# A change to a kernel

A Trainium2 kernel in raw Bass. Each change is traced through the code before it is run; then its result is given, and at the end why.

## The inputs

The reference program's inputs, by name, type and shape:

~~~text
L0_attn_x: float32 [8, 2048, 512]
L0_attn_Wq: float32 [512, 512]
L0_attn_Wk: float32 [512, 512]
L0_attn_Wv: float32 [512, 512]
L0_attn_Wo: float32 [512, 512]
L0_attn_Wg: float32 [512, 512]
L0_attn_Wb: float32 [512, 16]
L0_attn_cq_w: float32 [512, 4]
L0_attn_cq_b: float32 [512]
L0_attn_ck_w: float32 [512, 4]
L0_attn_ck_b: float32 [512]
L0_attn_cv_w: float32 [512, 4]
L0_attn_cv_b: float32 [512]
L0_attn_nw: float32 [32]
L0_ffn_weight: float32 [512, 512]
L0_ffn_bias: float32 [512]
~~~

## The kernel

This version passes the check below. Parts that the changes do not touch are left out, as marked.

~~~python
from contextlib import ExitStack
import concourse.bass as bass
from concourse import mybir
F32 = mybir.dt.float32
U32 = mybir.dt.uint32
ALU = mybir.AluOpType
ACT = mybir.ActivationFunctionType
AX_X = mybir.AxisListType.X
P = 128
D = 512
C = 32
H4 = P // C
Q4 = D // P
G = 256
NC = G // C
NT = G // P
# ... lines 17 to 27 left out
    def __init__(self, sem, per, first_group=0):
        self.sem, self.per = sem, per
        self.credit = (SLACK + first_group) * per
    def after(self, group, n):
        k, c = group
        return k * (2 * self.per) + ((c + SLACK) * self.per + n)
def back(group, n):
    return (group[0], group[1] - n)
def parity(group):
    return group[1] % 2
def index(group):
    return group[0] * 2 + group[1]
def build(nc, x, Wq, Wk, Wv, Wo, Wg, Wb, cq_w, cq_b, ck_w, ck_b, cv_w, cv_b, nw, Wf, bias, out):
    groups = x.shape[0] * x.shape[1] // G
    with ExitStack() as ctx:
        def sb(name, shape, dt=F32):
            return ctx.enter_context(nc.sbuf_tensor(name, [P] + shape, dt))
        signals = []
        def signal(name, per, first_group=0):
            s = Signal(ctx.enter_context(nc.semaphore(name)), per, first_group)
            signals.append(s)
            return s
# ... lines 50 to 63 left out
        x_in = sb("x_in", [NT, D])
        x_n = sb("x_n", [NT, D])
        x_t = sb("x_t", [Q4, G])
        beta_tanh = sb("beta_tanh", [G])
        beta_tok = sb("beta_tok", [NC, C])
        beta = sb("beta", [Q4, NC])
# ... lines 70 to 96 left out
        gate = [sb(f"gate{p}", [Q4, G]) for p in range(2)]
# ... lines 98 to 102 left out
        o_gated = sb("o_gated", [Q4, G])
        x_res = sb("x_res", [NT, D])
        y_sb = sb("y_sb", [NT, D])
        x_1 = [sb(f"x_1{p}", [NT, D]) for p in range(2)]
        z_q = sb("z_q", [NT, D])
        step_q = sb("step_q", [NT, D])
        o_ch = step_q[:].rearrange("p s n -> p (s n)").rearrange("p (q c t) -> p q c t", q=Q4, c=NC)
        amax = sb("amax", [NT, D // C])
        scale_q = sb("scale_q", [NT, D // C])
        inv_scale = sb("inv_scale", [NT, D // C])
        x_d = sb("x_d", [NT, D])
        x_dt = sb("x_dt", [Q4, G])
        f_sb = sb("f_sb", [NT, D])
        norms = ["ln1", "lny", "ln2", "lnf"]
        bn = {n: sb("bn_" + n, [NT, 6]) for n in norms}
# ... lines 118 to 131 stand in the diff
        gram_full = signal("gram_full", 4)
        gate_full = signal("gate_full", 2)
        z_full = signal("z_full", NC, -1)
        u_full = signal("u_full", NC, -1)
        s_full = signal("s_full", NC, -1)
        o_full = signal("o_full", NC, -1)
        y_full = signal("y_full", 2, -2)
        dt_full = signal("dt_full", 2, -3)
        f_full = signal("f_full", 2, -3)
        xt_made = signal("xt_made", 2)
# ... lines 142 to 144 left out
        silu_made = signal("silu_made", 6)
        square_made = signal("square_made", 2)
        gate_made = signal("gate_made", 2)
# ... lines 148 to 156 left out
        vtok_made = signal("vtok_made", 1)
        inv_begun = signal("inv_begun", 1)
        inv_step = signal("inv_step", 2 * (C - 2))
        invt_made = signal("invt_made", 1)
        state_got = signal("state_got", 1, -1)
        state_put = signal("state_put", 1, -1)
# ... lines 163 to 174 stand in the diff
        weights_in = sem("weights_in")
        init_pool = sem("init_pool")
        init_dve = sem("init_dve")
        wq_chain = sem("wq_chain")
# ... lines 179 to 191 stand in the diff
        emptied = {"beta": (tanh_made, 0, 1)}
        for n in range(2):
            emptied[f"x{n}"] = (xt_made, 0, n + 1)
            emptied[f"d{n}"] = (dt_made, 3, n + 1)
            emptied[f"f{n}"] = (f_made, 3, n + 1)
            emptied[f"y{n}"] = (y_made, 2, n + 1)
            emptied[f"g{n}"] = (gate_made, 0, n + 1)
# ... lines 199 to 202 left out
        stage_of = {"x": "front", "b": "front", "k": "front", "q": "front", "v": "front",
                    "d": "last", "f": "last", "y": "tail", "g": "front"}
        def stage(name):
            return "front" if name.startswith("gram") else stage_of[name[0]]
        def bank_before(name, body, stages_by_body):
            n = order.index(name)
# ... lines 209 to 215 left out
        ALL = ("front", "back", "tail", "last")
        END = [("back", "tail", "last"), ("tail", "last"), ("last",)]
# ... lines 218 to 223 left out
        x_g = x.rearrange("b (t s p) d -> (b t) p s d", s=NT, p=P)
        out_g = out.rearrange("b (t s p) d -> (b t) p s d", s=NT, p=P)
# ... lines 226 to 228 left out
        def rows(view, group):
            g = index(group)
            n = g % BATCH * steps_t + g // BATCH
            return view[n] if isinstance(n, int) else view[bass.ds(n, 1)].rearrange("o p s d -> (o p) s d")
        def slot(group):
            g = index(group) + BATCH
# ... lines 235 to 240 left out
        def _(sp):
            for s in signals:
                if s.credit:
                    sp.sem_inc(s.sem, s.credit)
            sp.dma_start(x_in[:], rows(x_g, (0, 0))).then_inc(x_loaded.sem, 16)
            for name, w in zip("qkvg", (Wq, Wk, Wv, Wg)):
                sp.dma_start(w_proj[name][:], w.rearrange("(c p) n -> p c n", p=P)).then_inc(weights_in, 16)
            sp.dma_start(w_o[:], Wo.rearrange("(c p) n -> p c n", p=P)).then_inc(weights_in, 16)
            sp.dma_start(x_t[:].rearrange("p a b -> p (a b)")[:, 0:Q4 * 16].rearrange("p (c h) -> p c h", c=Q4),
                         Wb.rearrange("(c p) h -> p c h", p=P)).then_inc(weights_in, 16)
            for t, (w, b) in enumerate(((ck_w, ck_b), (cq_w, cq_b), (cv_w, cv_b))):
                sp.dma_start(conv_w[:, t], w.rearrange("(m p) j -> p m j", p=P)).then_inc(weights_in, 16)
                sp.dma_start(conv_b[:, t], b.rearrange("(m p) -> p m", p=P), allow_slow_non_contiguous=True).then_inc(weights_in, 16)
            for h in range(H4):
                sp.dma_start(nw_col[C * h:C * h + C], nw.rearrange("(p o) -> p o", o=1)).then_inc(weights_in, 16)
            sp.dma_start(bias_row[:], bias.rearrange("(o n) -> o n", o=1).broadcast_to([P, D])).then_inc(weights_in, 16)
            sp.dma_start(x_d[:], Wf[0:G].rearrange("(s p) n -> p s n", p=P)).then_inc(weights_in, 16)
            sp.wait_ge(wt_full, 2)
# ... lines 259 to 265 stand in the diff
                sp.dma_start(x_res[:], rows(x_g, g)).then_inc(res_loaded.sem, 16)
            def store(g):
                sp.wait_ge(out_made.sem, out_made.after(g, 2))
                sp.dma_start(rows(out_g, g), f_sb[:]).then_inc(stored.sem, 16)
            for n in range(4):
# ... lines 271 to 275 left out
            with sp.Fori(2, groups // 2 - 1) as k:
# ... lines 277 to 286 left out
            sp.wait_ge(stored.sem, stored.after((0, groups - 1), 16))
        @block.tensor
        def _(pe):
            pe.wait_ge(init_pool, init_pool_steps)
            for half in range(2):
                pe.wait_ge(wq_chain, 10 * (half + 1))
                if half:
                    pe.wait_ge(wt_moved, NT * half)
                for s in range(NT):
# ... lines 296 to 299 left out
            pe.wait_ge(init_dve, 1)
            pe.wait_ge(wt_moved, 2 * NT)
            def open_bank(name, body, by_body):
                s, value = bank_before(name, body, by_body)
                pe.wait_ge(s.sem, value)
# ... lines 305 to 311 stand in the diff
            def project_beta(g, body, by_body):
                b = open_bank("beta", body, by_body)
                pe.wait_ge(xt_made.sem, xt_made.after(g, 2))
                for kc in range(Q4):
                    last = pe.matmul(b[:, 0:G], w_b[:, kc], x_t[:, kc], start=(kc == 0), stop=(kc == Q4 - 1))
                last.then_inc(beta_full.sem, 1)
            def project(name, half, part, g, body, by_body, full):
                b = bank[bank_no[f"{name}{half}"]]
                if part == 0:
                    open_bank(f"{name}{half}", body, by_body)
                col = P * (2 * half + part)
                for kc in range(Q4):
                    last = pe.matmul(b[:, G * part:G * part + G], w_proj[name][:, kc, col:col + P], x_t[:, kc],
                                     start=(kc == 0), stop=(kc == Q4 - 1))
                if part == 1:
# ... lines 327 to 333 stand in the diff
                        r = slice(C * h, C * h + C)
                        last = pe.matmul(b[r, c], kq[parity(g)][r, 0, q, C * c:C * c + C],
                                         kq[parity(g)][r, :, q, C * c:C * c + C], start=True, stop=True)
                last.then_inc(gram_full.sem, 1)
            def tiles(dst, lhs, rhs_of, first=None, stop=True):
                for q in range(Q4):
                    for h in range(H4):
                        r = slice(C * h, C * h + C)
                        start = True if first is None else (first and q == 0)
                        last = pe.matmul(dst[r, C * q:C * q + C], lhs(r, q), rhs_of(r, q), start=start, stop=stop,
                                         skip_group_check=first is not None)
                return last
            def read_state(g, c):
# ... lines 347 to 350 left out
                pe.sem_inc(held, 1)
                key, st = kq[parity(g)], state[c % 2]
                tiles(chain_ps, lambda r, q: key[r, 0, q, C * c:C * c + C], lambda r, q: st[r, q]).then_inc(z_full.sem, 1)
                pe.wait_ge(o_made.sem, o_made.after(g, c - 1))
                pe.sem_inc(held, 1)
                tiles(o_ps[c % 2], lambda r, q: key[r, 1, q, C * c:C * c + C], lambda r, q: st[r, q], first=True, stop=False)
            def solve(g, c):
# ... lines 358 to 360 left out
                pe.sem_inc(held, 1)
                tiles(chain_ps, lambda r, q: inv_t[r, q * NC + c], lambda r, q: rhs[r, q]).then_inc(u_full.sem, 1)
            def update(g, c):
                pe.wait_ge(u_made.sem, u_made.after(g, c + 1))
                pe.sem_inc(held, 1)
                p = parity(g)
                tiles(chain_ps, lambda r, q: k_tok[p][r, q, c], lambda r, q: u_sb[r, q]).then_inc(s_full.sem, 1)
                tiles(o_ps[c % 2], lambda r, q: p_t[p][r, q, c], lambda r, q: u_sb[r, q], first=False).then_inc(o_full.sem, 1)
            def project_out(g, n, kcs, body, by_body):
# ... lines 370 to 376 stand in the diff
                    last.then_inc(y_full.sem, 1)
            def turn_d(g, n, body, by_body):
                b = open_bank(f"d{n}", body, by_body)
                pe.wait_ge(quant_made.sem, quant_made.after(g, 10))
                for kc in range(Q4):
# ... lines 382 to 392 left out
            def body(i, stages, by_body):
                g0, g1, g2, g3 = (back(i, n) for n in range(4))
                for c in range(NC):
                    for n, step in enumerate((read_state, solve, update)):
                        if "back" in stages:
                            step(g1, c)
                        for item in plan[3 * c + n].split():
# ... lines 400 to 403 left out
                            if name == "beta":
# ... lines 405 to 409 left out
                            elif name[0] == "d":
                                turn_d(g3, int(name[1]), i, by_body)
                            elif name[0] == "f":
                                linear(g3, int(name[1]), kcs, i, by_body)
                            elif name[0] == "y":
                                project_out(g2, int(name[1]), kcs, i, by_body)
# ... lines 416 to 420 left out
        def _(act):
            for half in range(2):
                for s in range(NT):
                    act.wait_ge(wt_full, NT * half + s + 1)
                    act.activation(w_f[:, :, P * (NT * half + s):P * (NT * half + s) + P],
# ... lines 426 to 430 left out
            def move_x(g, n):
                act.wait_ge(gate_full.sem, gate_full.after(back(g, 1), 2))
                act.wait_ge(xt_full.sem, xt_full.after(g, n + 1))
                act.activation(x_t[:, :, P * n:P * n + P],
                               bank[bank_no[f"x{n}"]][:].rearrange("p (c t) -> p c t", c=Q4), ACT.Copy).then_inc(xt_made.sem, 1)
            def beta_half_tanh(g):
                act.wait_ge(beta_full.sem, beta_full.after(g, 1))
                act.wait_ge(scales_made.sem, scales_made.after(back(g, 1), 1))
                act.activation(beta_tanh[:], bank[bank_no["beta"]][:, 0:G], ACT.Tanh, scale=0.5).then_inc(tanh_made.sem, 1)
# ... lines 440 to 444 left out
            def first_tap(g, item):
                t, half = item // 2, item % 2
                name = "kqv"[t] + str(half)
                b = bank[bank_no[name]][:].rearrange("p (m t) -> p m t", m=2)
                act.wait_ge(proj_full.sem, proj_full.after(g, item + 1))
                act.wait_ge(conv_made.sem, conv_made.after(g, 6 * (item - 1)))
                act.activation(raw[item % 2][:, :, TAPS - 1:TAPS - 1 + G], b, ACT.Copy).then_inc(raw_made.sem, 1)
                act.wait_ge(silu_made.sem, silu_made.after(g, item - 1))
                for m in range(2):
                    ch = 2 * half + m
                    act.activation(acc[item % 2][:, m], b[:, m], ACT.Identity, scale=conv_w[:, t, ch, TAPS - 1:TAPS],
                                   bias=conv_b[:, t, ch:ch + 1]).then_inc(tap_made.sem, 1)
            def silu(g, item):
                t, half = item // 2, item % 2
                act.wait_ge(conv_made.sem, conv_made.after(g, 6 * (item + 1)))
                if item == 0:
                    act.wait_ge(o_full.sem, o_full.after(back(g, 2), NC))
                if item == 4:
                    act.wait_ge(vtok_made.sem, vtok_made.after(back(g, 1), 1))
                dst = v_ch[:, 2 * half:2 * half + 2] if t == 2 else kq[parity(g)][:, t, 2 * half:2 * half + 2]
                act.activation(dst, acc[item % 2][:], ACT.Silu).then_inc(silu_made.sem, 1)
            def square_of(g, t):
                act.wait_ge(silu_made.sem, silu_made.after(g, 2 * t + 2))
                if t == 0:
                    act.wait_ge(o_stat.sem, o_stat.after(back(g, 2), 1))
                else:
# ... lines 471 to 477 stand in the diff
            def move_o(g, c):
                if c == 0:
                    act.wait_ge(o_norm.sem, o_norm.after(back(g, 2), 2))
                act.wait_ge(o_full.sem, o_full.after(g, c + 1))
                act.activation(o_tok[parity(g)][:, c], o_ps[c % 2][:, 0:P].rearrange("p (q v) -> p q v", q=Q4), ACT.Copy).then_inc(o_made.sem, 1)
            def square_o(g):
                act.wait_ge(o_made.sem, o_made.after(g, NC))
                act.wait_ge(scales_made.sem, scales_made.after(last_front(back(g, -1)), 7))
                act.activation(square[:].rearrange("p a b v -> p (a b v)"),
                               o_tok[parity(g)][:].rearrange("p c q v -> p (c q v)"), ACT.Square).then_inc(osq_made.sem, 1)
            def move_y(g, n):
# ... lines 489 to 494 stand in the diff
                if front:
                    move_x(g0, 0)
                    move_x(g0, 1)
# ... lines 498 to 505 stand in the diff
                    first_tap(g0, 1)
# ... lines 507 to 549 stand in the diff
        @block.vector
        def _(dve):
            for t in (inv_t, k_tok[1], p_t[1], kq[1], a_v[1], neg_b[1], state_all, hist, o_tok[0], o_tok[1], gate[0], gate[1],
                      x_res, x_1[0], x_1[1], z_q, w_b):
                dve.memset(t[:], 0.0)
# ... lines 555 to 563 left out
            dve.tensor_scalar(w_o[:], w_o[:], nw_col[:], None, ALU.mult)
            def per_block(view):
                return view[:, :, None].broadcast_to([P, view.shape[1], C])
            def quantise(src):
                blocks = "p s (b e) -> p (s b) e"
                flat = "p s b -> p (s b)"
                t, st = z_q[:].rearrange("p s n -> p (s n)"), step_q[:].rearrange("p s n -> p (s n)")
                steps = (
                    lambda: dve.tensor_reduce(amax[:].rearrange(flat), src[:].rearrange(blocks, e=C), AX_X, ALU.max,
                                              apply_absolute_value=True),
                    lambda: dve.tensor_scalar(scale_q[:], amax[:], 1.0 / FP6_MAX, EPS_MX, ALU.mult, ALU.max),
                    lambda: dve.reciprocal(inv_scale[:], scale_q[:]),
                    lambda: dve.tensor_tensor(z_q[:].rearrange(blocks, e=C), src[:].rearrange(blocks, e=C),
                                              per_block(inv_scale[:].rearrange(flat)), ALU.mult),
                    lambda: dve.tensor_scalar(st.bitcast(U32), t.bitcast(U32), 0x7F800000, None, ALU.bitwise_and),
                    lambda: dve.tensor_scalar(st, st, 1.0, None, ALU.max),
                    lambda: dve.scalar_tensor_tensor(t, st, -2.0 ** -23, t, ALU.mult, ALU.add),
                    lambda: dve.scalar_tensor_tensor(t, st, ROUND, t, ALU.mult, ALU.add),
                    lambda: dve.scalar_tensor_tensor(t, st, -ROUND, t, ALU.mult, ALU.add),
                    lambda: dve.tensor_tensor(x_d[:].rearrange(blocks, e=C), z_q[:].rearrange(blocks, e=C),
                                              per_block(scale_q[:].rearrange(flat)), ALU.mult),
                )
                return steps
            for half in range(2):
                dve.wait_ge(weights_in, 16 * (n_weight_dmas + half))
                for n, step in enumerate(quantise(x_d)):
                    if n or half:
                        dve.wait_ge(wq_chain, 10 * half + n)
                    step().then_inc(wq_chain, 1)
            dve.drain().then_inc(prepared, 1)
            def norm_stats(name, g, n, src, ready):
# ... lines 595 to 621 stand in the diff
                ms = slice(2 * half, 2 * half + 2)
                kept = hist[:, slot(g), t, ms]
                kept = kept.rearrange("p o m j -> p (o m) j")
                dve.wait_ge(conv_made.sem, conv_made.after(g, 6 * (item - 1)))
                dve.tensor_scalar(r[:, :, 0:TAPS - 1], kept, 1.0, None, ALU.mult).then_inc(hist_moved.sem, 1)
                dve.wait_ge(raw_made.sem, raw_made.after(g, item + 1))
                dve.wait_ge(hist_moved.sem, hist_moved.after(g, 2 * item + 1))
                dve.tensor_scalar(kept, r[:, :, G:G + TAPS - 1], 1.0, None, ALU.mult).then_inc(hist_moved.sem, 1)
                dve.wait_ge(tap_made.sem, tap_made.after(g, 2 * item + 2))
                for j in range(TAPS - 1):
                    for m in range(2):
                        if j:
                            dve.wait_ge(conv_made.sem, conv_made.after(g, 6 * item + 2 * (j - 1) + m + 1))
                        dve.scalar_tensor_tensor(a[:, m], r[:, m, j:j + G], conv_w[:, t, 2 * half + m, j:j + 1], a[:, m],
                                                 ALU.mult, ALU.add).then_inc(conv_made.sem, 1)
            def make_beta(g):
# ... lines 638 to 642 left out
                dve.tensor_scalar(beta[:].rearrange("p q c -> p c q"), beta_tok[:, :, 0:Q4], 0.5, 0.5,
                                  ALU.mult, ALU.add).then_inc(s.sem, 1)
            def key_scales(g):
                s = scales_made
                dve.wait_ge(square_made.sem, square_made.after(g, 1))
                dve.tensor_reduce(ssk[:].rearrange("p q c -> p (q c)"), square[:].rearrange("p q c t -> p (q c) t"), AX_X,
                                  ALU.add, apply_transpose=True).then_inc(s.sem, 1)
                dve.wait_ge(s.sem, s.after(g, 3))
                dve.tensor_scalar(ssk_eps[:], ssk[:], EPS_L2, None, ALU.add).then_inc(s.sem, 1)
                dve.wait_ge(s.sem, s.after(g, 4))
                dve.reciprocal(rk2[:], ssk_eps[:]).then_inc(s.sem, 1)
                dve.wait_ge(s.sem, s.after(g, 5))
                dve.scalar_tensor_tensor(neg_b[parity(g)][:], beta[:], -1.0, rk2[:], ALU.mult, ALU.mult).then_inc(s.sem, 1)
            def query_term(g):
# ... lines 657 to 661 left out
                dve.tensor_scalar(q_term[parity(g)][:].rearrange("p c q -> p q c"), ssq[:], EPS_RMS * C,
                                  EPS_RMS * C * EPS_L2, ALU.mult, ALU.add).then_inc(s.sem, 1)
            def take_gram(g, q):
                b = bank[bank_no[f"gram{q}"]][:].rearrange("p (c a i) -> p c a i", c=NC, a=2)
                dve.wait_ge(gram_full.sem, gram_full.after(g, q + 1))
                dve.wait_ge(scales_made.sem, scales_made.after(g, 6))
                dve.wait_ge(inv_begun.sem, inv_begun.after(back(g, 1), 1))
                dve.tensor_tensor(neg_b_gram[:, NC * q:NC * q + NC], b[:, :, 0], per_block(neg_b[parity(g)][:, q]),
                                  ALU.mult).then_inc(gram_made.sem, 1)
                dve.wait_ge(o_full.sem, o_full.after(back(g, 2), NC))
                dve.tensor_tensor(p_t[parity(g)][:, q], b[:, :, 1], mask_incl[:, None, :].broadcast_to([P, NC, C]),
                                  ALU.mult).then_inc(gram_made.sem, 1)
            def turn_keys(g):
                dve.wait_ge(silu_made.sem, silu_made.after(g, 2))
                dve.wait_ge(s_full.sem, s_full.after(back(g, 2), NC))
                dve.transpose(k_tok[parity(g)][:].rearrange("p q c t -> p (q c t)"),
                              kq[parity(g)][:, 0].rearrange("p q t -> p (q t)")).then_inc(ktok_made.sem, 1)
            def turn_values(g):
                dve.wait_ge(silu_made.sem, silu_made.after(g, 6))
                dve.wait_ge(kscale_made.sem, kscale_made.after(back(g, 1), 3))
                dve.wait_ge(o_stat.sem, o_stat.after(back(g, 2), 3))
# ... lines 683 to 689 left out
            def eliminate(g, j):
# ... lines 691 to 697 left out
                dve.tensor_tensor(o, inv[:, j + 1:, j:j + 1].broadcast_to([P, n, j]),
                                  inv[:, j:j + 1, 0:j].broadcast_to([P, n, j]), ALU.mult).then_inc(s.sem, 1)
# ... lines 700 to 705 left out
            def get_state(g):
                dve.wait_ge(state_put.sem, state_put.after(back(g, 1), 1))
                dve.tensor_scalar(state[0][:], state_all[:, slot(g)].rearrange("p o q v -> p (o q) v"), 1.0, None, ALU.mult).then_inc(state_got.sem, 1)
            def put_state(g):
                dve.wait_ge(state_made.sem, state_made.after(g, NC))
                dve.tensor_scalar(state_all[:, slot(g)].rearrange("p o q v -> p (o q) v"), state[0][:], 1.0, None, ALU.mult).then_inc(state_put.sem, 1)
            def make_rhs(g, c):
                p, s = parity(g), rhs_made
                dve.wait_ge(z_full.sem, z_full.after(g, c + 1))
                dve.wait_ge(s.sem, s.after(g, 2 * c))
                dve.tensor_tensor(z_scaled[:], chain_ps[:, 0:P].rearrange("p (q v) -> p q v", q=Q4), per_block(neg_b[p][:, :, c]),
                                  ALU.mult).then_inc(s.sem, 1)
# ... lines 718 to 734 left out
            def o_variance(g):
                s = o_stat
# ... lines 737 to 740 left out
                dve.wait_ge(o_norm.sem, o_norm.after(back(g, 1), 1))
                dve.scalar_tensor_tensor(o_var[:], o_mean[:], 1.0 / C, q_term[parity(g)][:], ALU.mult, ALU.add)\
                   .then_inc(s.sem, 1)
            def turn_o(g):
                s = o_stat
# ... lines 746 to 758 stand in the diff
                for n in range(NT):
                    norm_stats("ln2", g, n, x_1[parity(g)], (x1_made.sem, x1_made.after(g, n + 1)))
            def quantise_part(g, part):
                s = quant_made
# ... lines 763 to 771 stand in the diff
                        dve.wait_ge(dt_full.sem, dt_full.after(back(g, 1), 2))
                    steps[n]().then_inc(s.sem, 1)
            def add_bias(g, n):
                dve.wait_ge(stored.sem, stored.after(back(g, 1), 16))
# ... lines 776 to 838 stand in the diff
                    for n, step in enumerate((make_rhs, make_u, make_state)):
                        if rec:
                            step(g1, c)
                        if end:
                            last_part(3 * c + n)
                        if tail:
                            tail_part(3 * c + n)
                        if front:
# ... lines 847 to 849 left out
                if front:
# ... lines 851 to 853 left out
        def _(pool):
# ... lines 855 to 866 left out
            pool.wait_ge(init_pool, init_pool_steps)
            pool.wait_ge(init_dve, 1)
            def make_rstd(name, g):
                s = rstd_made[name]
                pool.wait_ge(norm_made[name].sem, norm_made[name].after(g, 4))
# ... lines 872 to 878 stand in the diff
                pool.tensor_tensor(rk[:].rearrange("p q c -> p (q c)"), ssk_eps[:].rearrange("p q c -> p (q c)"),
                                   minus_half[:], ALU.pow).then_inc(s.sem, 1)
                pool.wait_ge(s.sem, s.after(g, 1))
                pool.tensor_tensor(a_scale[:], beta[:], rk[:], ALU.mult).then_inc(s.sem, 1)
            def blocks_times(dst, src, scale):
                return pool.tensor_tensor(dst.rearrange("p a b e -> p (a b) e"), src.rearrange("p a b e -> p (a b) e"),
                                          scale.rearrange("p a b -> p (a b)")[:, :, None].broadcast_to([P, Q4 * NC, C]), ALU.mult)
            def scale_values(g):
                s = kscale_made
                pool.wait_ge(s.sem, s.after(g, 2))
                pool.wait_ge(vtok_made.sem, vtok_made.after(g, 1))
                pool.wait_ge(rhs_made.sem, rhs_made.after(back(g, 2), 2 * NC))
                blocks_times(a_v[parity(g)][:], v_tok[:], a_scale[:]).then_inc(s.sem, 1)
            def mask_gram(g, q):
                pool.wait_ge(gram_made.sem, gram_made.after(g, 2 * q + 1))
                m = neg_b_gram[:, NC * q:NC * q + NC]
                pool.tensor_tensor(m, m, mask_rows[:, None, :].broadcast_to([P, NC, C]), ALU.mult).then_inc(gram_masked.sem, 1)
            def scale_o(g):
                s = o_norm
                pool.wait_ge(o_stat.sem, o_stat.after(g, 2))
                pool.tensor_tensor(o_rstd[:].rearrange("p c q -> p (c q)"), o_var[:].rearrange("p c q -> p (c q)"),
                                   minus_half[:], ALU.pow).then_inc(s.sem, 1)
                pool.wait_ge(s.sem, s.after(g, 1))
# ... lines 902 to 916 stand in the diff
                g0, g1, g2, g3 = (back(i, n) for n in range(4))
# ... lines 918 to 938 stand in the diff
            bodies(pool, body)
_INS = ['L0_attn_x', 'L0_attn_Wq', 'L0_attn_Wk', 'L0_attn_Wv', 'L0_attn_Wo', 'L0_attn_Wg', 'L0_attn_Wb', 'L0_attn_cq_w',
        'L0_attn_cq_b', 'L0_attn_ck_w', 'L0_attn_ck_b', 'L0_attn_cv_w', 'L0_attn_cv_b', 'L0_attn_nw', 'L0_ffn_weight',
        'L0_ffn_bias']
def kernel(**inputs):
# ... lines 944 to 958 left out
~~~

## The check

Each version is built for the chip and then run in the instruction-level simulator with its race detector on. The run must end, and the outputs must be finite and agree with the reference within bounds. A version can fail by a data race, a semaphore race, a deadlock, NaN or inf, wrong values, a read of memory that it has not written, or a refusal by the build. The simulator fills memory that was never written with NaN and refuses most reads of bytes that still belong to an earlier tile. The race detector takes semaphore waits and drains, with what follows from them, as order. Queue order serves between TensorE's matmuls and transposes, except in the row-tile case below; on another engine it does not order a compute instruction's write after an earlier compute instruction's read, whatever the distance. It also counts as data races, when nothing orders them, two engines on one PSUM bank and 32-partition quadrant, reads included; two matmuls from different row tiles of one tiling mode into one bank and quadrant; and two Pool instructions in which different Q7 cores both read or both write the same 16 partitions, the cores being counted from each operand's start partition. A wait on an engine's compute instruction covers its earlier compute instructions. Most reads of SBUF or PSUM bytes last written under another tensor's name are refused, padding included.

## Change 1, to the kernel above

~~~diff
--- before.py
+++ after.py
@@ -118,14 +118,16 @@
         mv = {n: sb("mv_" + n, [NT, 2]) for n in norms}
         ve = {n: sb("ve_" + n, [NT]) for n in norms}
         rstd = {n: sb("rstd_" + n, [NT]) for n in norms}
+        shift = {n: sb("shift_" + n, [NT]) for n in norms}
         bank = [ctx.enter_context(nc.psum_tensor(f"bank{b}", [P, D], F32)) for b in range(BANKS)]
         chain_ps = ctx.enter_context(nc.psum_tensor("chain_ps", [P, D], F32))
         o_ps = [ctx.enter_context(nc.psum_tensor(f"o_ps{p}", [P, D], F32)) for p in range(2)]
         x_loaded = signal("x_loaded", 16)
         res_loaded = signal("res_loaded", 16)
         stored = signal("stored", 16)
-        norm_made = {n: signal("norm_" + n, 6, f) for n, f in zip(norms, (0, -2, -2, -3))}
-        rstd_made = {n: signal("rstd_" + n, 2, f) for n, f in zip(norms, (0, -2, -2, -3))}
+        norm_made = {n: signal("norm_" + n, 4, f) for n, f in zip(norms, (0, -2, -2, -3))}
+        rstd_made = {n: signal("rstd_" + n, 4, f) for n, f in zip(norms, (0, -2, -2, -3))}
+        normed = {n: signal("normed_" + n, 2, f) for n, f in zip(norms, (0, -2, -2, -3))}
         xt_full = signal("xt_full", 2)
         beta_full = signal("beta_full", 1)
         proj_full = signal("proj_full", 6)
@@ -163,12 +165,13 @@
         rhs_made = signal("rhs_made", 2 * NC, -1)
         u_made = signal("u_made", NC, -1)
         state_made = signal("state_made", NC, -1)
-        o_stat = signal("o_stat", 4, -2)
+        o_stat = signal("o_stat", 3, -2)
         quant_made = signal("quant_made", 10, -3)
         f_made = signal("f_made", 2, -3)
         kscale_made = signal("kscale_made", 3)
         gram_masked = signal("gram_masked", Q4)
         o_norm = signal("o_norm", 2, -2)
+        gated = signal("gated", 1, -2)
         x1_made = signal("x1_made", 2, -2)
         out_made = signal("out_made", 2, -3)
         held = sem("held")
@@ -179,13 +182,13 @@
         wt_full = sem("wt_full")
         wt_moved = sem("wt_moved")
         prepared = sem("prepared")
-        plan = ("x0 x1", "beta k0.0", "k0.1",
-                "k1.0 k1.1", "q0.0", "q0.1 d0 d1",
-                "q1.0", "q1.1 y0.0", "y0.1 y1.0",
-                "y1.1 v0.0", "v0.1", "gram0",
+        plan = ("x0 x1", "k0.0", "k0.1 beta",
+                "k1.0 k1.1", "q0.0", "q0.1 q1.0",
+                "q1.1", "d0 d1 v0.0", "gram0",
                 "gram1", "gram2", "gram3",
-                "v1.0", "v1.1 f0.0", "f0.1",
-                "f1.0", "f1.1 g0.0", "g0.1",
+                "v0.1", "y0.0 y0.1", "y1.0",
+                "y1.1 v1.0", "v1.1", "f0.0 f0.1",
+                "f1.0", "f1.1", "g0.0 g0.1",
                 "g1.0", "g1.1", "")
         order = list(dict.fromkeys(item.split(".")[0] for slot_items in plan for item in slot_items.split()))
         bank_no = {name: n % BANKS for n, name in enumerate(order)}
@@ -259,7 +262,7 @@
             sp.dma_start(x_d[:], Wf[G:2 * G].rearrange("(s p) n -> p s n", p=P)).then_inc(weights_in, 16)
             sp.wait_ge(init_dve, 1)
             def load_next(i):
-                sp.wait_ge(norm_made["ln1"].sem, norm_made["ln1"].after(i, 6))
+                sp.wait_ge(normed["ln1"].sem, normed["ln1"].after(i, 2))
                 sp.dma_start(x_in[:], rows(x_g, (i[0], i[1] + 1))).then_inc(x_loaded.sem, 16)
             def load_residual(g):
                 sp.wait_ge(x1_made.sem, x1_made.after(back(g, 1), 2))
@@ -305,7 +308,7 @@
                 return bank[bank_no[name]]
             def turn_x(g, n, body, by_body):
                 b = open_bank(f"x{n}", body, by_body)
-                pe.wait_ge(norm_made["ln1"].sem, norm_made["ln1"].after(g, 5 + n))
+                pe.wait_ge(normed["ln1"].sem, normed["ln1"].after(g, n + 1))
                 for kc in range(Q4):
                     last = pe.transpose(b[:, P * kc:P * kc + P], x_n[:, n, P * kc:P * kc + P], ident[:])
                 last.then_inc(xt_full.sem, 1)
@@ -327,7 +330,7 @@
                     last.then_inc(full.sem, 1)
             def gram(q, g, body, by_body):
                 b = open_bank(f"gram{q}", body, by_body)[:].rearrange("p (c a i) -> p c a i", c=NC, a=2)
-                pe.wait_ge(silu_made.sem, silu_made.after(g, 4))
+                pe.wait_ge(silu_made.sem, silu_made.after(g, 3 + q // 2))
                 pe.sem_inc(held, 1)
                 for c in range(NC):
                     for h in range(H4):
@@ -370,7 +373,7 @@
                 b = bank[bank_no[f"y{n}"]]
                 if kcs[0] == 0:
                     open_bank(f"y{n}", body, by_body)
-                    pe.wait_ge(o_stat.sem, o_stat.after(g, 4))
+                    pe.wait_ge(gated.sem, gated.after(g, 1))
                 for kc in kcs:
                     last = pe.matmul(b[:], o_gated[:, kc, P * n:P * n + P], w_o[:, kc], start=(kc == 0), stop=(kc == Q4 - 1))
                 if kcs[-1] == Q4 - 1:
@@ -471,7 +474,7 @@
                     act.wait_ge(scales_made.sem, scales_made.after(g, 3))
                 act.activation(square[:].rearrange("p q c t -> p q (c t)"), kq[parity(g)][:, t], ACT.Square).then_inc(square_made.sem, 1)
             def gate_silu(g, half):
-                act.wait_ge(o_stat.sem, o_stat.after(back(g, 2), 4))
+                act.wait_ge(gated.sem, gated.after(back(g, 2), 1))
                 act.wait_ge(gate_full.sem, gate_full.after(g, half + 1))
                 act.activation(gate[parity(g)][:, 2 * half:2 * half + 2],
                                bank[bank_no[f"g{half}"]][:].rearrange("p (m t) -> p m t", m=2), ACT.Silu).then_inc(gate_made.sem, 1)
@@ -489,6 +492,18 @@
                 act.wait_ge(x1_made.sem, x1_made.after(back(g, 1), n + 1))
                 act.wait_ge(y_full.sem, y_full.after(g, n + 1))
                 act.activation(y_sb[:, n], bank[bank_no[f"y{n}"]][:], ACT.Copy).then_inc(y_made.sem, 1)
+            def norm_rows(name, g, dst, src):
+                act.wait_ge(rstd_made[name].sem, rstd_made[name].after(g, 4))
+                for n in range(NT):
+                    act.activation(dst[:, n], src[:, n], ACT.Identity, scale=rstd[name][:, n:n + 1],
+                                   bias=shift[name][:, n:n + 1]).then_inc(normed[name].sem, 1)
+            def norm_x(g):
+                act.wait_ge(xt_full.sem, xt_full.after(back(g, 1), 2))
+                norm_rows("ln1", g, x_n, x_in)
+            def norm_x1(g):
+                act.wait_ge(quant_made.sem, quant_made.after(back(g, 1), 10))
+                norm_rows("ln2", g, z_q, x_1[parity(g)])
+            norm_x((0, 0))
             def body(i, stages, by_body):
                 g0, g1, g2, g3 = (back(i, n) for n in range(4))
                 front, rec, tail, end = (s in stages for s in ALL)
@@ -498,8 +513,8 @@
                 if tail:
                     square_o(g2)
                 if front:
+                    first_tap(g0, 0)
                     beta_half_tanh(g0)
-                    first_tap(g0, 0)
                 if rec:
                     move_o(g1, 0)
                 if front:
@@ -507,43 +522,50 @@
                     silu(g0, 0)
                 if rec:
                     move_o(g1, 1)
+                if front:
+                    first_tap(g0, 2)
+                    silu(g0, 1)
+                    square_of(g0, 0)
+                    first_tap(g0, 3)
+                    silu(g0, 2)
                 if end:
                     move_d(g3, 0)
                     move_d(g3, 1)
-                if front:
-                    first_tap(g0, 2)
-                    silu(g0, 1)
-                    first_tap(g0, 3)
-                    square_of(g0, 0)
-                    silu(g0, 2)
                 if rec:
                     move_o(g1, 2)
-                if tail:
-                    move_y(g2, 0)
                 if front:
                     silu(g0, 3)
-                if tail:
-                    move_y(g2, 1)
-                if front:
-                    first_tap(g0, 4)
                     square_of(g0, 1)
                 if rec:
                     move_o(g1, 3)
                 if front:
-                    silu(g0, 4)
+                    first_tap(g0, 4)
+                if tail:
+                    move_y(g2, 0)
                 if rec:
                     move_o(g1, 4)
+                if tail:
+                    move_y(g2, 1)
                 if front:
                     first_tap(g0, 5)
+                    silu(g0, 4)
+                    norm_x(back(g0, -1))
+                if tail:
+                    norm_rows("lny", g2, y_sb, y_sb)
                 if rec:
                     move_o(g1, 5)
                 if front:
                     silu(g0, 5)
-                    gate_silu(g0, 0)
                 if rec:
                     move_o(g1, 6)
                 if front:
+                    gate_silu(g0, 0)
+                if tail:
+                    norm_x1(g2)
+                if front:
                     gate_silu(g0, 1)
+                if end:
+                    norm_rows("lnf", g3, f_sb, f_sb)
                 if rec:
                     move_o(g1, 7)
             bodies(act, body)
@@ -595,27 +617,13 @@
                 s = norm_made[name]
                 dve.wait_ge(*ready)
                 if n == 0:
-                    dve.wait_ge(s.sem, s.after(back(g, 1), 6))
-                    dve.wait_ge(rstd_made[name].sem, rstd_made[name].after(back(g, 1), 1))
+                    dve.wait_ge(rstd_made[name].sem, rstd_made[name].after(back(g, 1), 4))
                 dve.bn_stats(bn[name][:, n], src[:, n]).then_inc(s.sem, 1)
                 dve.wait_ge(s.sem, s.after(g, 2 * n + 1))
                 dve.sem_inc(held, 1)
                 dve.bn_aggr(mv[name][:, n], bn[name][:, n]).then_inc(s.sem, 1)
-            def normalise(name, g, n, dst, src):
-                s = norm_made[name]
-                if name == "ln2":
-                    dve.wait_ge(quant_made.sem, quant_made.after(back(g, 1), 10))
-                dve.wait_ge(s.sem, s.after(g, 4))
-                dve.wait_ge(rstd_made[name].sem, rstd_made[name].after(g, 2))
-                dve.tensor_scalar(dst[:, n], src[:, n], mv[name][:, n, 0:1], rstd[name][:, n:n + 1],
-                                  ALU.subtract, ALU.mult).then_inc(s.sem, 1)
-            def norm_x_stats(g):
-                for n in range(NT):
-                    norm_stats("ln1", g, n, x_in, (x_loaded.sem, x_loaded.after(g, 16)))
-            def norm_x(g):
-                dve.wait_ge(xt_full.sem, xt_full.after(back(g, 1), 2))
-                for n in range(NT):
-                    normalise("ln1", g, n, x_n, x_in)
+            def norm_x_stats(g, n):
+                norm_stats("ln1", g, n, x_in, (x_loaded.sem, x_loaded.after(g, 16)))
             def convolve(g, item):
                 t, half = item // 2, item % 2
                 r, a = raw[item % 2], acc[item % 2]
@@ -746,13 +754,6 @@
                 dve.wait_ge(o_norm.sem, o_norm.after(g, 2))
                 dve.wait_ge(quant_made.sem, quant_made.after(back(g, 1), 9))
                 dve.transpose(o_ch.rearrange("p q c t -> p c q t"), o_scaled).then_inc(s.sem, 1)
-            def gate_o(g):
-                s = o_stat
-                dve.wait_ge(s.sem, s.after(g, 3))
-                dve.wait_ge(gate_made.sem, gate_made.after(g, 2))
-                dve.wait_ge(y_full.sem, y_full.after(back(g, 1), 2))
-                dve.tensor_tensor(o_gated[:], o_ch.rearrange("p q c t -> p q (c t)"), gate[parity(g)][:], ALU.mult)\
-                   .then_inc(s.sem, 1)
             def norm_y_stats(g, n):
                 norm_stats("lny", g, n, y_sb, (y_made.sem, y_made.after(g, n + 1)))
             def norm_x1_stats(g):
@@ -763,9 +764,9 @@
                 steps = quantise(z_q)
                 for n in part:
                     if n == 4:
-                        dve.wait_ge(o_stat.sem, o_stat.after(g, 4))
+                        dve.wait_ge(gated.sem, gated.after(g, 1))
                     if n == 0:
-                        dve.wait_ge(norm_made["ln2"].sem, norm_made["ln2"].after(g, 6))
+                        dve.wait_ge(normed["ln2"].sem, normed["ln2"].after(g, 2))
                     else:
                         dve.wait_ge(s.sem, s.after(g, n))
                     if n == 9:
@@ -776,63 +777,48 @@
                 dve.wait_ge(f_full.sem, f_full.after(g, n + 1))
                 dve.tensor_tensor(f_sb[:, n], bank[bank_no[f"f{n}"]][:], bias_row[:], ALU.add).then_inc(f_made.sem, 1)
                 norm_stats("lnf", g, n, f_sb, (f_made.sem, f_made.after(g, n + 1)))
-            norm_x_stats((0, 0))
-            norm_x((0, 0))
+            for n in range(NT):
+                norm_x_stats((0, 0), n)
             def body(i, stages, by_body):
                 g0, g1, g2, g3 = (back(i, n) for n in range(4))
                 front, rec, tail, end = (s in stages for s in ALL)
                 def front_part(n):
+                    if n in (3, 5, 6, 8, 14, 17):
+                        convolve(g0, (3, 5, 6, 8, 14, 17).index(n))
                     if n == 4:
                         make_beta(g0)
-                        norm_x_stats(back(g0, -1))
-                    if n in (5, 7, 8, 9):
-                        convolve(g0, {5: 0, 7: 1, 8: 2, 9: 3}[n])
+                    if n in (7, 12):
+                        norm_x_stats(back(g0, -1), (n - 7) // 5)
                     if n == 9:
+                        key_scales(g0)
+                    if 9 <= n < 13:
+                        take_gram(g0, n - 9)
+                    if n == 10:
                         turn_keys(g0)
-                    if n == 10:
-                        key_scales(g0)
-                    if n in (11, 12, 13, 14):
-                        take_gram(g0, n - 11)
                     if n == 12:
                         query_term(g0)
-                    if n == 14:
-                        convolve(g0, 4)
-                    if n == 15:
+                    if n == 13:
                         begin_inverse(g0)
-                    if n == 17:
-                        convolve(g0, 5)
                     if n == 19:
                         turn_values(g0)
-                    if n == 20:
-                        norm_x(back(g0, -1))
-                    eliminated = {15: 1, 16: 4, 17: 6, 18: 10, 19: 12, 20: 15, 21: 20, 22: 26, 23: C - 1}
-                    if n in eliminated:
-                        for j in range(eliminated.get(n - 1, 1), eliminated[n]):
+                    eliminated = (1, 4, 8, 10, 13, 15, 17, 19, 21, 24, 28, C - 1)
+                    if n > 12:
+                        for j in range(eliminated[n - 13], eliminated[n - 12]):
                             eliminate(g0, j)
                 def tail_part(n):
-                    if n == 3:
+                    if n == 4:
                         o_variance(g2)
-                    if n == 6:
+                    if n == 7:
                         turn_o(g2)
-                        gate_o(g2)
-                    if n in (10, 11):
-                        norm_y_stats(g2, n - 10)
-                    if n == 13:
-                        normalise("lny", g2, 0, y_sb, y_sb)
-                        normalise("lny", g2, 1, y_sb, y_sb)
-                    if n == 16:
+                    if n in (15, 17):
+                        norm_y_stats(g2, (n - 15) // 2)
+                    if n == 20:
                         norm_x1_stats(g2)
-                    if n == 18:
-                        normalise("ln2", g2, 0, z_q, x_1[parity(g2)])
-                        normalise("ln2", g2, 1, z_q, x_1[parity(g2)])
                 def last_part(n):
-                    if n < 4:
-                        quantise_part(g3, (range(0, 4), range(4, 7), range(7, 9), range(9, 10))[n])
-                    if n in (18, 20):
-                        add_bias(g3, (n - 18) // 2)
-                    if n == 22:
-                        normalise("lnf", g3, 0, f_sb, f_sb)
-                        normalise("lnf", g3, 1, f_sb, f_sb)
+                    if n in (0, 1, 2, 4):
+                        quantise_part(g3, {0: range(0, 4), 1: range(4, 7), 2: range(7, 9), 4: range(9, 10)}[n])
+                    if n in (18, 21):
+                        add_bias(g3, (n - 18) // 3)
                 if rec:
                     get_state(g1)
                 for c in range(NC):
@@ -872,7 +858,13 @@
                 pool.sem_inc(held, 1)
                 pool.tensor_scalar(ve[name][:], mv[name][:, :, 1], EPS_LN, None, ALU.add).then_inc(s.sem, 1)
                 pool.wait_ge(s.sem, s.after(g, 1))
+                pool.wait_ge(normed[name].sem, normed[name].after(back(g, 1), 2))
                 pool.tensor_tensor(rstd[name][:], ve[name][:], minus_half[:, 0:NT], ALU.pow).then_inc(s.sem, 1)
+                pool.wait_ge(s.sem, s.after(g, 2))
+                pool.tensor_tensor(shift[name][:], mv[name][:, :, 0], rstd[name][:], ALU.mult).then_inc(s.sem, 1)
+                pool.wait_ge(s.sem, s.after(g, 3))
+                pool.sem_inc(held, 1)
+                pool.tensor_scalar(shift[name][:], shift[name][:], -1.0, None, ALU.mult).then_inc(s.sem, 1)
             def key_norms(g):
                 s = kscale_made
                 pool.wait_ge(scales_made.sem, scales_made.after(g, 4))
@@ -902,15 +894,21 @@
                 pool.wait_ge(o_stat.sem, o_stat.after(back(g, 1), 3))
                 pool.wait_ge(kscale_made.sem, kscale_made.after(last_front(back(g, -1)), 3))
                 blocks_times(o_scaled, o_tok[parity(g)][:], o_rstd[:]).then_inc(s.sem, 1)
+            def gate_o(g):
+                pool.wait_ge(o_stat.sem, o_stat.after(g, 3))
+                pool.wait_ge(gate_made.sem, gate_made.after(g, 2))
+                pool.wait_ge(y_full.sem, y_full.after(back(g, 1), 2))
+                pool.tensor_tensor(o_gated[:], o_ch.rearrange("p q c t -> p q (c t)"), gate[parity(g)][:], ALU.mult)\
+                    .then_inc(gated.sem, 1)
             def add_residual(g):
                 pool.wait_ge(res_loaded.sem, res_loaded.after(g, 16))
                 pool.wait_ge(out_made.sem, out_made.after(back(g, 2), 2))
                 for n in range(NT):
-                    pool.wait_ge(norm_made["lny"].sem, norm_made["lny"].after(g, 5 + n))
+                    pool.wait_ge(normed["lny"].sem, normed["lny"].after(g, n + 1))
                     pool.tensor_tensor(x_1[parity(g)][:, n], y_sb[:, n], x_res[:, n], ALU.add).then_inc(x1_made.sem, 1)
             def add_x1(g):
                 for n in range(NT):
-                    pool.wait_ge(norm_made["lnf"].sem, norm_made["lnf"].after(g, 5 + n))
+                    pool.wait_ge(normed["lnf"].sem, normed["lnf"].after(g, n + 1))
                     pool.tensor_tensor(f_sb[:, n], f_sb[:, n], x_1[parity(g)][:, n], ALU.add).then_inc(out_made.sem, 1)
             make_rstd("ln1", (0, 0))
             def body(i, stages, by_body):
@@ -918,21 +916,21 @@
                 front, rec, tail, end = (s in stages for s in ALL)
                 if tail:
                     scale_o(g2)
-                if front:
-                    key_norms(g0)
+                    gate_o(g2)
+                if front:
                     mask_gram(g0, 0)
                     mask_gram(g0, 1)
+                    mask_gram(g0, 2)
+                    mask_gram(g0, 3)
+                    make_rstd("ln1", back(g0, -1))
+                    key_norms(g0)
                 if tail:
                     make_rstd("lny", g2)
-                if front:
-                    mask_gram(g0, 2)
-                    mask_gram(g0, 3)
+                    add_residual(g2)
+                if front:
+                    scale_values(g0)
                 if tail:
-                    add_residual(g2)
                     make_rstd("ln2", g2)
-                if front:
-                    make_rstd("ln1", back(g0, -1))
-                    scale_values(g0)
                 if end:
                     make_rstd("lnf", g3)
                     add_x1(g3)
~~~

### Trace

1. Hunks in order.
- `shift` buffers added. `norm_made` falls 6→4, `rstd_made` rises 2→4, `normed` (2 per group) is new, `o_stat` falls 4→3, `gated` is new.
- `plan` is reordered, so `order` and `bank_no` change.
- `load_next` and `turn_x` wait on `normed`; `gram` waits `3 + q // 2`; `project_out` and `gate_silu` wait on `gated`.
- ScalarE gains `norm_rows`, `norm_x`, `norm_x1`, and its body is reordered.
- VectorE loses `normalise`, `norm_x` and `gate_o`; its slots move.
- Pool gains the shift operations and `gate_o`; its body is reordered.

2. Counts. `norm_stats` gives 2 increments for each of two tiles: 4. `make_rstd` gives ve, pow, mult and negate: 4. `norm_rows` gives 2. `o_stat` ends at 3 in `turn_o`. Credits: `gated` starts with SLACK-2. `quantise_part` for group -3 waits (SLACK-3)+1 = SLACK-2, which is met. `normed["ln2"]` for -3 needs (SLACK-2)*2, equal to its credit. `normed["ln1"]` for -1 needs SLACK*2, also equal.

3. Start. VectorE runs stats for (0,0), Pool runs `make_rstd("ln1", (0, 0))`, and ScalarE runs `norm_x((0, 0))` after `rstd_made` 4. `turn_x` then waits for `normed`. No read precedes its writer: `shift` is written by the Pool mult before its in-place negate, with `s.after(g, 3)` between them.

4. Can the removed waits expose bn, mv, ve or rstd? `norm_stats` at n == 0 now waits `rstd_made...after(back(g, 1), 4)`. Count 4 follows the Pool read of mv for `shift`, and follows `norm_made` 4, which ends the `bn_aggr` reads. The next ve write waits for the new `norm_made` 4, so the old pow is finished. Old ScalarE reads of rstd and shift are covered by `pool.wait_ge(normed[name].sem, ... after(back(g, 1), 2))` before pow. Closed.

5. Data of each norm.
- x_in: `load_next` waits `normed` 2, which implies that the stats reads are done. x_n: `norm_x` waits `xt_full` 2 of the preceding group.
- y_sb: in-place writing follows rstd 4, hence both bn reads. Pool adds after `normed` n+1, and `move_y` waits for the former `x1_made`.
- z_q: `norm_x1` waits `quant_made` 10 of the group before, and quantise waits `normed` 2. The x_1 rewrite waits `out_made` two groups back, which lies behind that normalisation.
- f_sb: `add_x1` follows `normed`; `add_bias` follows `stored`.

6. `gate_o` on Pool has only SBUF operands: `o_ch`, gate and `o_gated`. It waits `o_stat` 3, `gate_made` 2 and `y_full` 2 of the group before. Does step_q get overwritten beneath it? Quantise step 4, the first write of step_q, waits `gated` of that group. The following `turn_o` waits `quant_made` 9, after the last step_q read. gate is rewritten only after `gated` two groups back. Dummy group -2 reads the zeroed gate[0].

7. `gram`: items k0, k1, q0, q1 are silu counts 1 to 4. q = 0 and 1 need k0 and q0, so count 3; q = 2 and 3 need count 4. The formula gives 3, 3, 4, 4.

8. Banks. Three other PSUM tensors of 2 KiB leave at most 5 of 8 banks. Taking BANKS as 5 (its line is left out), 21 names give: x0 0, x1 1, k0 2, beta 3, k1 4, q0 0, q1 1, d0 2, d1 3, v0 4, gram0-3 0-3, y0 4, y1 0, v1 1, f0 2, f1 3, g0 4, g1 0. v0 completes at slot 12 and y0 opens at 13; y1 completes at 15 and g1 opens at 21. No bank has two unfinished owners. `bank_before` is partly left out.

9. Deadlock, early slots of a middle trip. TensorE slot 2 gives k0 and beta. ScalarE does `first_tap` 0, tanh, `move_o` 0, tap 1. VectorE convolves 0 at n=3, then at n=4 does quantise 9, `o_variance`, `make_beta`. Slot 6 `read_state` c=2 needs `move_o` 0, already passed. `silu` 0, `move_o` 1, tap 2, `silu` 1, `square_of` 0 need n=3, slot 5 and n=5; `o_stat` 1 came at n=4. Tap 3 needs slot 6, and `silu` 2 needs n=6. Gram0 at slot 8 then has count 3.

10. Middle slots. d0 and d1 at slot 7 need `quant_made` 10, given at n=4. `move_d` empties banks 2 and 3 before gram2 and gram3. `silu` 3 needs convolve 3 at n=8. `key_scales` at n=9 needs the issued `square_of` 0; it precedes every `take_gram`. `square_of` 1 needs scales 3 from n=9, and `query_term` at n=12 follows. Pool `gate_o` needs `turn_o` at n=7, then masks 0-3 follow takes at n=9 to 12, before `begin_inverse` at 13. Pool ln1 needs stats at n=7 and 12, whose x_in load was released by the former body's `normed`.

11. Late slots. Tap 4 follows slot 12; y0 at 13 then opens. `move_y` 0 and 1 follow slots 13 and 15. Tap 5 needs slot 16, `silu` 4 needs n=14. `norm_rows("lny")` needs stats at n=15 and 17, which precede convolve 5 at n=17. Slot 18 needs only `move_o` 4; slot 21 needs `move_o` 5, behind lny but needing only n=17. `silu` 5 permits `turn_values` at n=19, and ln2 stats at n=20 follow `add_residual`. `gate_silu` 0 needs slot 20. ln2 on ScalarE needs n=20. lnf needs `add_bias` 1 at n=21, and f1 ended at slot 19. `move_o` 7 needs slot 23. No cycle appears. Without front stages these chains only shorten.

12. Pool reordering: a_scale is rewritten by `key_norms` while an older `scale_values` might read it. `scale_o`, earlier in the body, waits `kscale_made` 3 of the last front group, which closes this. The waits at the head of `make_beta` are left out. All added Pool operands start at partition 0, so both operations assign the same cores.

13. Inverse: eliminated has 12 entries; n=13..23 uses indices 0..11 and covers j=1..30 once. Activation computes `func(scale * in + bias)`, as the Trainium skill's "ScalarE: Activation LUTs" states; Identity with rstd and -mean*rstd equals the removed subtraction and multiplication. [P,1] scale and bias operands are legal. Space grows by four two-element buffers; the total cannot be formed.

14. Weighing: no printed fault was found. The riskiest access is Pool's read of `o_ch` inside step_q, closed by the `gated` wait before quantise step 4. The remaining risk is in the left-out bank selection and waits. The forecast is a pass.

Verdict before the run: it passes the check (chance of passing: 83 in 100).

### Result

The version failed with a data race.

~~~text
RaceCondition: Single-core race (core 0)
READ(x_t) without proper synchronization with prior op WRITE(x_t) which is Activation instruction #7, but this READ is only synchronized with Activation instructions through #6.
Prior Instruction I-3237 : ACT Activation wait:S[xt_full]>=R[Activation_tmp_3234] out=[dt.float32@x_t_set:[[1024, 128], [256, 4], [1, 128]]] in=[dt.float32@bank0_set:[[512, 128], [1, 512]], 0, 1, 0] func=ActivationFunctionType.Copy  update:S[xt_made]++1
Current Instruction I-397 :  PE Matmult wait:S[f_made]>=R[PE_tmp_394] out=[dt.float32@bank2_set:[[512, 128], [1, 256]]] in=[dt.float32@x_t_set:[[1024, 128], [1, 256]], dt.float32@w_k_set:[[2048, 128], [1, 128]]] start_tensor_calc=True stop_tensor_calc=False tile_size=(128, 128) tile_position=(0, 0) 
~~~

## Trying a fix

The message says that matmul I-397, which reads `x_t` with `w_k` into `bank2`, is ordered only behind Activation instruction #6, while instruction #7, I-3237, writes `x_t` in `move_x` and increments `xt_made`. `project` opens its bank and reads `x_t` at once; its only printed wait is the one in `open_bank`, here on `f_made` for the bank's former owner f0. Among the printed readers of `x_t`, only `project_beta` has a wait of its own for `xt_made` 2. The old plan ran beta before k0.0, so TensorE's queue carried that wait to every projection. The line `plan = ("x0 x1", "k0.0", "k0.1 beta",` puts k0.0 first and leaves it uncovered. The repair needs both `xt_made` counts before k0.0. Waiting in `project` keeps the new plan and makes each projection, the gate ones included, independent of beta's place.

~~~diff
--- before.py
+++ after.py
@@ -323,4 +323,5 @@
                 if part == 0:
                     open_bank(f"{name}{half}", body, by_body)
+                    pe.wait_ge(xt_made.sem, xt_made.after(g, 2))
                 col = P * (2 * half + part)
                 for kc in range(Q4):
~~~

Both `move_x` copies now precede every projection's first read, and part 1 follows in TensorE's queue. The wait adds no count or space. It cannot close a cycle through k0: the copies stand at the head of ScalarE's body and need only slot 0's transposes and the former group's gate projections. Likely remaining risks are left-out waits around `make_beta` and the bank choice, which the early stop may have hidden. The printed orders of the norms and `gated` recount cleanly, so a pass is expected. Chance of passing: 87 in 100.

The patched version passed the check.

The run confirms that a wait on `xt_made` in `project` removes the race; the patched version was not run on a chip. The patch cures the fault and gives up no part of the plan. Only k0 needs the wait, since later projections follow in TensorE's queue. That the gate projections also go through `project` rests on left-out calls. The left-out waits around `make_beta` were named as a guess.

## Why change 1 failed

The rule that decides the case, from the stated check: a TensorE read of `x_t` must be ordered after ScalarE's write by semaphore waits or drains, or by what follows from them; a wait earlier in TensorE's queue serves. Before the change, the order `"beta k0.0"` put the wait of `project_beta` ahead of every projection in the same queue.

A chip is exposed too: the Trainium skill's architecture overview says a matmul and another engine's copy are ordered only by a semaphore, so k0 could use stale or half-written `x_t`.

The trace in hindsight. Step 3's "No read precedes its writer" is false: it was argued for `shift` alone, and k0 reads `x_t` with no wait on `move_x`. Step 9's "TensorE slot 2 gives k0 and beta" is true of progress, but the step checked only that work could proceed, never whether k0's inputs were ready. Step 1 had reduced the plan hunk to "`order` and `bank_no` change", and steps 5 and 8 followed norm buffers and banks but never `x_t`.

The assumption was that moving an item in `plan` moves only its matmuls. Reading slot 1 of both plans against `project_beta` and `project` shows the lost order. Step 14 then found "no printed fault", although the lost order shows in the printed plans, `project_beta` and `project` (the calls of `project_beta` and `project` are left out), and named the `o_ch` access as riskiest, although that one is closed by `gated`. The bank table of step 8 and the range of j in step 13 recount correctly.

To carry over. When a plan of TensorE work is reordered, list for each moved item the waits it performs on behalf of later items. Then check that the new first reader of each shared operand, here `x_t`, still comes after a wait on its writer.
